# A change to a kernel

A Trainium2 kernel in raw Bass. Each change is traced through the code before it is run; then its result is given, and at the end why.

## The inputs

From the reference program:

~~~python
kernel_name = 'mk_gnn_ffn_d1_gnn_r32_29fac0'
~~~

The reference program's inputs, by name, type and shape:

~~~text
x: float32 [3125, 256]
src: int32 [50000]
dst: int32 [50000]
edge_weight: float32 [50000]
L0_gnn_W: float32 [256, 256]
L0_gnn_b: float32 [256]
L0_ffn_sW1: float32 [256, 256]
L0_ffn_sb1: float32 [256]
L0_ffn_sW2: float32 [256, 128]
L0_ffn_sb2: float32 [128]
L0_ffn_sW3: float32 [128, 256]
L0_ffn_sb3: float32 [256]
L0_ffn_eW1: float32 [4, 256, 128]
L0_ffn_eb1: float32 [4, 128]
L0_ffn_eW2: float32 [4, 128, 64]
L0_ffn_eb2: float32 [4, 64]
L0_ffn_eW3: float32 [4, 64, 256]
L0_ffn_eb3: float32 [4, 256]
L0_ffn_gW: float32 [256, 4]
L0_ffn_gb: float32 [4]
~~~

## The kernel

This version passes the check below.

~~~python
from contextlib import ExitStack
import concourse.bass as bass
from concourse import mybir
P = 128
F32 = mybir.dt.float32
BF16 = mybir.dt.bfloat16
I32 = mybir.dt.int32
ALU = mybir.AluOpType
ACT = mybir.ActivationFunctionType
AX_X = mybir.AxisListType.X
LN_EPS = 1e-5
N_NODES, N_EDGES, D = 3125, 50000, 256
KD = D // P
N_TILES = -(-N_NODES // P)
TAIL = N_NODES - (N_TILES - 1) * P
PAIR = 2 * P
N_PAIRS = N_NODES // PAIR
N_CHUNKS = -(-N_EDGES // P)
TAIL_EDGES = N_EDGES - (N_CHUNKS - 1) * P
STEP = 8
BATCH = 8
PER_PAIR = PAIR // STEP
BATCHES = PER_PAIR // BATCH
COLS = -(-N_CHUNKS // BATCH) * BATCH
MARGIN = 44
WINDOW = STEP + 2 * MARGIN
LAST_CHUNKS = N_CHUNKS - N_PAIRS * PER_PAIR
LOW = -(-MARGIN // STEP)
CARRY = STEP * (max(LOW, LAST_CHUNKS) - 1) + STEP + MARGIN
SUMS = PAIR + CARRY
E = 4
H1 = 6
GEN = 4
assert N_EDGES == N_NODES * P // STEP and COLS % GEN == 0 and SUMS <= 512
assert LOW < LAST_CHUNKS <= BATCH and CARRY >= TAIL
def build(nc, x, ends, ends_tail, wgt, wgt_tail, gnn_wt, gnn_b, sw1, ew1, b1,
          sw2, ew2, b2, sw3, ew3, b3, gate_w, gate_b, out, force_general=False):
    table = nc.dram_tensor("normalised_rows", [N_NODES, D], F32)
    with ExitStack() as ctx:
        def sb(name, shape, dt=F32):
            return ctx.enter_context(nc.sbuf_tensor(name, shape, dt))
        def bank(name):
            return ctx.enter_context(nc.psum_tensor(name, [P, 512], F32))
        def sem(name):
            return ctx.enter_context(nc.semaphore(name))
        x_sb = sb("x_sb", [P, N_TILES, D])
        xn_all = sb("xn_all", [P, N_TILES, D])
        stats0 = sb("stats0", [P, N_TILES, 6])
        mv0 = sb("mv0", [P, N_TILES, 2])
        std0 = sb("std0", [P, N_TILES])
        rstd0 = sb("rstd0", [P, N_TILES])
        row_stats = sb("row_stats", [P, PER_PAIR, 6])
        row_mv = sb("row_mv", [P, PER_PAIR, 2])
        row_std = sb("row_std", [P, PER_PAIR])
        row_rstd = sb("row_rstd", [P, PER_PAIR])
        row_shift = sb("row_shift", [P, PER_PAIR])
        shift0 = sb("shift0", [P, N_TILES])
        eps = sb("eps", [P, 1])
        ends_all = sb("ends_all", [P, COLS, 2], I32)
        src_all, dst_i = ends_all[:, :, 0], ends_all[:, :, 1]
        dst_f = sb("dst_f", [P, COLS])
        rel_all = sb("rel_all", [P, COLS])
        w_all = sb("w_all", [P, COLS])
        starts = sb("starts", [P, COLS])
        away = sb("away", [P, COLS])
        away_max = sb("away_max", [P, 1])
        farthest = sb("farthest", [1, 1])
        flag = sb("flag", [1, 1], I32)
        src_now = sb("src_now", [P, 2, PER_PAIR], I32)
        rel_now = sb("rel_now", [P, 2, PER_PAIR])
        w_now = sb("w_now", [P, 2, PER_PAIR])
        rows = sb("rows", [P, PER_PAIR, D])
        select = sb("select", [P, PER_PAIR, WINDOW])
        ident = sb("ident", [P, P])
        iota = sb("iota", [P, P])
        before = sb("before", [P, E, E])
        owner = sb("owner", [E + 1, 2, P])
        zero_l = sb("zero_l", [1, P], BF16)
        zero_r = sb("zero_r", [1, 512], BF16)
        gnn_wt_sb = sb("gnn_wt_sb", [P, KD, D])
        gnn_b_sb = sb("gnn_b_sb", [P, D])
        sw1_sb = sb("sw1_sb", [P, KD, D])
        ew1_sb = sb("ew1_sb", [P, KD, E, P])
        b1_sb = sb("b1_sb", [P, H1])
        sw2_sb = sb("sw2_sb", [P, KD, P])
        ew2_sb = sb("ew2_sb", [P, E, P])
        b2_sb = sb("b2_sb", [P, 3])
        sw3_sb = sb("sw3_sb", [P, D])
        ew3_sb = sb("ew3_sb", [P, 2, D])
        b3_sb = sb("b3_sb", [E + 1, D])
        gate_w_sb = sb("gate_w_sb", [P, KD, E])
        gate_b_sb = sb("gate_b_sb", [P, E])
        sums = [sb(f"sums{k}", [P, KD, SUMS]) for k in range(2)]
        x1 = sb("x1", [P, 2, D])
        stats = sb("stats", [P, 2, 6])
        mv = sb("mv", [P, 2, 2])
        std = sb("std", [P, 2])
        rstd = sb("rstd", [P, 2])
        xn = sb("xn", [P, 2, D])
        xt = sb("xt", [P, KD, PAIR])
        logit = sb("logit", [P, 2, E])
        top = sb("top", [P, 2])
        low = sb("low", [P, 2, E])
        ex = sb("ex", [P, 2, E])
        total = sb("total", [P, 2])
        inv = sb("inv", [P, 2])
        gate = sb("gate", [P, 2, E])
        gtop = sb("gtop", [P, 2])
        glow = sb("glow", [P, 2, E])
        gex = sb("gex", [P, 2, E])
        ahead = sb("ahead", [P, 2, E, E])
        tied = sb("tied", [P, 2, E, E])
        rank = sb("rank", [P, 2, E])
        kept = sb("kept", [P, 2, E])
        ktotal = sb("ktotal", [P, 2])
        kinv = sb("kinv", [P, 2])
        mix = sb("mix", [P, 2, E + 1])
        mix_t = sb("mix_t", [E + 1, PAIR])
        h1 = sb("h1", [P, H1, PAIR])
        h2 = sb("h2", [P, 3, PAIR])
        y = sb("y", [P, 2, D])
        agg_all = sb("agg_all", [P, KD, N_TILES * P])
        agg_ps = [ctx.enter_context(nc.psum_tensor(f"agg{k}_ps", [P, KD, 512], F32)) for k in range(2)]
        tok_ps = bank("tok_ps")
        mid_ps = bank("mid_ps")
        hid_ps = [bank(f"hid{k}_ps") for k in range(2)]
        experts2_ps, shared2_ps = hid_ps
        gen_select = select[:, :, :].rearrange("p j n -> p (j n)")[:, 0:GEN * P].rearrange(
            "p (j n) -> p j n", j=GEN)
        def by_half(t):
            return t[:, :].rearrange("p (k n) -> p k n", k=2)
        LG = 0
        MT = P
        s_x = [sem(f"s_x{g}") for g in range(7)]
        s_ends = sem("s_ends")
        s_edges = sem("s_edges")
        s_w = sem("s_w")
        s_pad = sem("s_pad")
        s_const = sem("s_const")
        s_stats0 = sem("s_stats0")
        s_var0 = sem("s_var0")
        s_std0 = sem("s_std0")
        s_rstd0 = sem("s_rstd0")
        s_shift0 = sem("s_shift0")
        s_normed = sem("s_normed")
        s_normed_v = sem("s_normed_v")
        s_row_stats = sem("s_row_stats")
        s_row_var = sem("s_row_var")
        s_row_std = sem("s_row_std")
        s_row_rstd = sem("s_row_rstd")
        s_row_shift = sem("s_row_shift")
        s_row_normed = sem("s_row_normed")
        s_edge = sem("s_edge")
        s_resid = sem("s_resid")
        s_table = sem("s_table")
        s_away = sem("s_away")
        s_away_t = sem("s_away_t")
        s_flag = sem("s_flag")
        s_src = sem("s_src")
        s_staged = sem("s_staged")
        s_rows = [sem(f"s_rows{j}") for j in range(PER_PAIR)]
        s_select = [sem(f"s_select{b}") for b in range(BATCHES)]
        s_used = [sem(f"s_used{b}") for b in range(BATCHES)]
        s_summed = sem("s_summed")
        s_copied = sem("s_copied")
        s_combined = sem("s_combined")
        steps_of_pair = (
            "lin x1 stats var std rstd xn turned xt logits h1a h1b h1 l2 h2 mix mix_turned spread mixt mixed end y "
            "logit top low ex total inv gate gtop ahead tied tied_before glow gex order rank kept "
            "ktotal kinv").split()
        s = {n: sem("ffn_" + n) for n in steps_of_pair}
        s_l1 = [sem(f"s_l1_{k}") for k in range(3)]
        s_held = {n: sem(f"s_held_{n}") for n in ("pool", "pe", "dve")}
        s_out = sem("s_out")
        s_gen_rows = [sem(f"s_gen_rows{j}") for j in range(GEN)]
        s_gen_idx = sem("s_gen_idx")
        s_gen_rel = sem("s_gen_rel")
        s_gen_sel = sem("s_gen_sel")
        s_gen_sum = sem("s_gen_sum")
        s_gen_add = sem("s_gen_add")
        groups = [(4 * g, 4) for g in range(6)] + [(N_TILES - 1, 1)]
        N_LOADS = 16
        block = ctx.enter_context(nc.Block())
        def tile_shape(tiles):
            return (2, P, PAIR) if tiles == 2 else (1, TAIL, TAIL)
        @block.sync
        def _(sp):
            sp.dma_start(ends_all[:, 0:N_CHUNKS - 1, :], ends).then_inc(s_ends, 16)
            sp.dma_start(w_all[:, 0:N_CHUNKS - 1], wgt).then_inc(s_edges, 16)
            for g, (t0, n) in enumerate(groups):
                if n == 4:
                    sp.dma_start(x_sb[:, t0:t0 + n, :],
                                 x[t0 * P:(t0 + n) * P, :].rearrange("(t p) d -> p t d", p=P)
                                 ).then_inc(s_x[g], 16)
                else:
                    sp.dma_start(x_sb[0:TAIL, t0, :], x[t0 * P:N_NODES, :]).then_inc(s_x[g], 16)
            for g, (t0, n) in enumerate(groups):
                sp.wait_ge(s_normed, g + 1)
                sp.wait_ge(s_normed_v, min(g + 1, 6))
                if n == 4:
                    sp.dma_start(table[t0 * P:(t0 + n) * P, :].rearrange("(t p) d -> p t d", p=P),
                                 xn_all[:, t0:t0 + n, :]).then_inc(s_table, 16)
                else:
                    sp.dma_start(table[t0 * P:N_NODES, :], xn_all[0:TAIL, t0, :]).then_inc(s_table, 16)
            def load(dst_ap, src_ap):
                sp.dma_start(dst_ap, src_ap).then_inc(s_w, 16)
            sp.wait_ge(s_pad, 6)
            load(gnn_b_sb[:, :], gnn_b.to_broadcast([P, D]))
            load(gnn_wt_sb[:, :, :], gnn_wt.rearrange("(k p) n -> p k n", p=P))
            load(gate_w_sb[:, :, :], gate_w.rearrange("(k p) n -> p k n", p=P))
            load(gate_b_sb[:, :], gate_b.to_broadcast([P, E]))
            load(sw1_sb[:, :, :], sw1.rearrange("(k p) n -> p k n", p=P))
            load(ew1_sb[:, :, :, :], ew1)
            for e in range(E):
                half = 64 * (e % 2)
                load(ew2_sb[:, e, half:half + 64], ew2[e])
            load(b1_sb[:, :], b1)
            load(sw2_sb[:, :, :], sw2.rearrange("(k p) n -> p k n", p=P))
            load(b2_sb[:, :], b2)
            load(sw3_sb[:, :], sw3)
            load(ew3_sb[:, :, :], ew3)
            load(b3_sb[:, :], b3)
            def store(q, tiles):
                sp.wait_ge(s["y"], q + 1)
                if tiles == 2:
                    sp.dma_start(out[bass.ds(q * PAIR, PAIR), :].rearrange("(t p) d -> p t d", p=P),
                                 y[:, :, :]).then_inc(s_out, 16)
                else:
                    sp.dma_start(out[N_PAIRS * PAIR:N_NODES, :], y[0:TAIL, 0, :]).then_inc(s_out, 16)
            with sp.Fori(0, N_PAIRS) as q:
                store(q, 2)
            store(N_PAIRS, 1)
            sp.wait_ge(s_out, 16 * (N_PAIRS + 1))
        @block.gpsimd
        def _(pool):
            pool.iota(starts[:, :], pattern=[[STEP, COLS]], base=-MARGIN, channel_multiplier=0,
                      allow_small_or_imprecise_dtypes=True).then_inc(s_const, 1)
            pool.iota(iota[:, :], pattern=[[1, P]], base=0, channel_multiplier=0,
                      allow_small_or_imprecise_dtypes=True).then_inc(s_const, 1)
            pool.memset(ident[:, :], 0.0).then_inc(s_const, 1)
            pool.memset(before[:, :, :], 1.0).then_inc(s_const, 1)
            pool.memset(owner[:, :, :], 1.0).then_inc(s_const, 1)
            pool.wait_ge(s_const, 5)
            pool.affine_select(out=ident[:, :], in_=ident[:, :], compare_op=ALU.not_equal, fill=1.0,
                               base=0, pattern=[[-1, P]], channel_multiplier=1).then_inc(s_const, 1)
            pool.affine_select(out=before[:, :, :], in_=before[:, :, :], compare_op=ALU.is_gt,
                               fill=0.0, base=0, pattern=[[1, E], [-1, E]],
                               channel_multiplier=0).then_inc(s_const, 1)
            pool.affine_select(out=owner[:, :, :], in_=owner[:, :, :], compare_op=ALU.is_ge,
                               fill=0.0, base=0, pattern=[[P, 2], [1, P]],
                               channel_multiplier=-64).then_inc(s_const, 1)
            pool.wait_ge(s_const, 8)
            pool.affine_select(out=owner[:, :, :], in_=owner[:, :, :], compare_op=ALU.is_ge,
                               fill=0.0, base=63, pattern=[[-P, 2], [-1, P]],
                               channel_multiplier=64).then_inc(s_const, 1)
            pool.wait_ge(s_src, 1)
            for j in range(PER_PAIR):
                pool.indirect_dma_start(
                    rows[:, j, :], None, x[:, :],
                    bass.IndirectOffsetOnAxis(ap=src_now[:, 0, j:j + 1], axis=0)
                ).then_inc(s_rows[j], 16)
            pool.wait_ge(s_table, 16 * len(groups))
            pool.wait_ge(s_flag, 1)
            def gather_pair(i, parity, chunks=PER_PAIR):
                pool.wait_ge(s_staged, i + 1)
                pool.sem_inc(s_held["pool"], 1)
                for j in range(chunks):
                    if j % BATCH == 0:
                        pool.wait_ge(s_used[j // BATCH], i)
                        pool.sem_inc(s_held["pool"], 1)
                    pool.indirect_dma_start(
                        rows[:, j, :], None, table[:, :],
                        bass.IndirectOffsetOnAxis(ap=src_now[:, parity, j:j + 1], axis=0)
                    ).then_inc(s_rows[j], 16)
            with pool.If(pool.value_load(flag[0:1, 0:1], min_val=0, max_val=1)):
                pool.wait_ge(s_row_normed, 1)
                with pool.Fori(0, COLS // GEN) as g:
                    pool.wait_ge(s_gen_idx, g + 1)
                    pool.sem_inc(s_held["pool"], 1)
                    for j in range(GEN):
                        pool.indirect_dma_start(
                            rows[:, j, :], None, table[:, :],
                            bass.IndirectOffsetOnAxis(ap=src_now[:, 1, j:j + 1], axis=0)
                        ).then_inc(s_gen_rows[j], 16)
            with pool.Else():
                gather_pair(1, 1)
                with pool.Fori(2, N_PAIRS, 2) as i:
                    gather_pair(i, 0)
                    gather_pair(i + 1, 1)
                gather_pair(N_PAIRS, 0, LAST_CHUNKS)
        @block.scalar
        def _(act):
            act.wait_ge(s_pad, 2)
            act.dma_start(ends_all[0:TAIL_EDGES, N_CHUNKS - 1:N_CHUNKS, :],
                          ends_tail).then_inc(s_edges, 16)
            act.dma_start(w_all[0:TAIL_EDGES, N_CHUNKS - 1:N_CHUNKS], wgt_tail).then_inc(s_edges, 16)
            act.wait_ge(s_pad, 7)
            for g, (t0, n) in enumerate(groups):
                r = P if n == 4 else TAIL
                act.wait_ge(s_var0, g + 1)
                act.activation(std0[0:r, t0:t0 + n], mv0[0:r, t0:t0 + n, 1], ACT.Sqrt,
                               bias=eps[0:r, :]).then_inc(s_std0, 1)
                act.wait_ge(s_shift0, g + 1)
                for t in range(t0, t0 + min(n, 3)):
                    last = act.activation(xn_all[0:r, t, :], x_sb[0:r, t, :], ACT.Identity,
                                          bias=shift0[0:r, t:t + 1], scale=rstd0[0:r, t:t + 1])
                last.then_inc(s_normed, 1)
            def normalise_rows(b):
                c = slice(b * BATCH, (b + 1) * BATCH)
                act.wait_ge(s_row_var, b + 1)
                act.activation(row_std[:, c], row_mv[:, c, 1], ACT.Sqrt,
                               bias=eps[:, :]).then_inc(s_row_std, 1)
                act.wait_ge(s_row_shift, b + 1)
                for j in range(b * BATCH, (b + 1) * BATCH):
                    last = act.activation(rows[:, j, :], rows[:, j, :], ACT.Identity,
                                          bias=row_shift[:, j:j + 1], scale=row_rstd[:, j:j + 1])
                last.then_inc(s_row_normed, 1)
            def copy_sums(q, parity):
                act.wait_ge(s_summed, q + 1)
                if not (isinstance(q, int) and q == 0):
                    act.wait_ge(s["lin"], q)
                act.activation(sums[parity][:, :, :], agg_ps[parity][:, :, 0:SUMS],
                               ACT.Copy).then_inc(s_copied, 1)
            def ffn(q, tiles):
                T, r, tok = tile_shape(tiles)
                first = isinstance(q, int) and q == 0
                n = q + 1
                act.wait_ge(s["var"], n)
                act.activation(std[0:r, 0:T], mv[0:r, 0:T, 1], ACT.Sqrt,
                               bias=eps[0:r, :]).then_inc(s["std"], 1)
                act.wait_ge(s["turned"], n)
                if not first:
                    act.wait_ge(s_l1[2], q)
                act.activation(xt[:, :, 0:tok], by_half(mid_ps)[:, :, 0:tok],
                               ACT.Copy).then_inc(s["xt"], 1)
                act.wait_ge(s["low"], n)
                act.activation(ex[0:r, 0:T, :], low[0:r, 0:T, :], ACT.Exp).then_inc(s["ex"], 1)
                if not first:
                    act.wait_ge(s["l2"], q)
                def relu1(k):
                    act.wait_ge(s_l1[k], n)
                    for m in (2 * k, 2 * k + 1):
                        last = act.activation(h1[:, m, 0:tok], by_half(hid_ps[k % 2])[:, m % 2, 0:tok],
                                              ACT.Relu, bias=b1_sb[:, m:m + 1])
                    last.then_inc(s[("h1a", "h1b", "h1")[k]], 1)
                relu1(0)
                act.wait_ge(s["glow"], n)
                act.activation(gex[0:r, 0:T, :], glow[0:r, 0:T, :], ACT.Exp).then_inc(s["gex"], 1)
                relu1(1)
                relu1(2)
                act.wait_ge(s["l2"], n)
                if not first:
                    act.wait_ge(s["end"], q)
                act.activation(h2[:, 0, 0:tok], shared2_ps[:, 0:tok], ACT.Relu, bias=b2_sb[:, 0:1])
                for k in range(2):
                    last = act.activation(h2[:, 1 + k, 0:tok], by_half(experts2_ps)[:, k, 0:tok],
                                          ACT.Relu, bias=b2_sb[:, 1 + k:2 + k])
                last.then_inc(s["h2"], 1)
            normalise_rows(0)
            act.wait_ge(s_flag, 1)
            with act.If(act.value_load(flag[0:1, 0:1], min_val=0, max_val=1)):
                ffn(0, 2)
                with act.Fori(1, N_PAIRS) as q:
                    ffn(q, 2)
                ffn(N_PAIRS, 1)
            with act.Else():
                for b in range(1, BATCHES):
                    normalise_rows(b)
                copy_sums(0, 0)
                ffn(0, 2)
                with act.Fori(1, N_PAIRS - 1, 2) as q:
                    copy_sums(q, 1)
                    ffn(q, 2)
                    copy_sums(q + 1, 0)
                    ffn(q + 1, 2)
                copy_sums(N_PAIRS - 1, 1)
                ffn(N_PAIRS - 1, 2)
                ffn(N_PAIRS, 1)
        @block.tensor
        def _(pe):
            pe.wait_ge(s_const, 9)
            pe.wait_ge(s_away, 1)
            pe.transpose(mid_ps[0:1, 0:P], away_max[:, :], ident[:, :]).then_inc(s_away_t, 1)
            pe.wait_ge(s_flag, 1)
            pe.wait_ge(s_pad, 7)
            def clear(parity):
                for k in range(KD):
                    pe.matmul(agg_ps[parity][:, k, 0:SUMS], zero_l[:, :], zero_r[:, 0:SUMS],
                              start=True, stop=False, skip_group_check=True)
            def add_chunk(j, parity, first_node):
                skip = max(-first_node, 0)
                for k in range(KD):
                    last = pe.matmul(agg_ps[parity][:, k, first_node + skip:first_node + WINDOW],
                                     rows[:, j, k * P:(k + 1) * P], select[:, j, skip:],
                                     start=False, stop=False, skip_group_check=True)
                return last
            def ffn(q, tiles, ready, sums_q):
                T, r, tok = tile_shape(tiles)
                first = isinstance(q, int) and q == 0
                n = q + 1
                def linear():
                    if first:
                        pe.wait_ge(s_w, 16 * N_LOADS)
                    pe.wait_ge(ready[0], ready[1])
                    if not first:
                        pe.wait_ge(s["y"], q)
                    for t in range(T):
                        for k in range(KD):
                            last = pe.matmul(tok_ps[0:r, t * D:(t + 1) * D],
                                             sums_q[:, k, t * P:t * P + r],
                                             gnn_wt_sb[:, k, :], start=(k == 0), stop=(k == KD - 1))
                    last.then_inc(s["lin"], 1)
                def turn():
                    pe.wait_ge(s["xn"], n)
                    if not first:
                        pe.wait_ge(s["mixt"], q)
                    for t in range(T):
                        for k in range(KD):
                            last = pe.transpose(mid_ps[:, k * PAIR + t * P:k * PAIR + t * P + r],
                                                xn[0:r, t, k * P:(k + 1) * P], ident[0:r, 0:r])
                    last.then_inc(s["turned"], 1)
                def logits():
                    pe.wait_ge(s["xt"], n)
                    for t in range(T):
                        for k in range(KD):
                            last = pe.matmul(mid_ps[0:r, LG + t * E:LG + (t + 1) * E],
                                             xt[:, k, t * P:t * P + r], gate_w_sb[:, k, :],
                                             start=(k == 0), stop=(k == KD - 1))
                    last.then_inc(s["logits"], 1)
                def layer1(b):
                    if b == 2:
                        pe.wait_ge(s["h1a"], n)
                    elif not first:
                        pe.wait_ge(s["h2"], q)
                    for m in (2 * b, 2 * b + 1):
                        for k in range(KD):
                            w = sw1_sb[:, k, m * P:(m + 1) * P] if m < 2 else ew1_sb[:, k, m - 2, :]
                            last = pe.matmul(by_half(hid_ps[b % 2])[:, m % 2, 0:tok], w, xt[:, k, 0:tok],
                                             start=(k == 0), stop=(k == KD - 1))
                    last.then_inc(s_l1[b], 1)
                def layer2():
                    pe.wait_ge(s["h1"], n)
                    for k in range(KD):
                        pe.matmul(shared2_ps[:, 0:tok], sw2_sb[:, k, :], h1[:, k, 0:tok],
                                  start=(k == 0), stop=(k == KD - 1))
                    for e in range(E):
                        last = pe.matmul(by_half(experts2_ps)[:, e // 2, 0:tok], ew2_sb[:, e, :],
                                         h1[:, 2 + e, 0:tok], start=(e % 2 == 0), stop=(e % 2 == 1))
                    last.then_inc(s["l2"], 1)
                def turn_gates():
                    pe.wait_ge(s["mix"], n)
                    for t in range(T):
                        last = pe.transpose(mid_ps[0:E + 1, MT + t * P:MT + t * P + r],
                                            mix[0:r, t, :], ident[0:r, 0:r])
                    last.then_inc(s["mix_turned"], 1)
                def spread():
                    pe.wait_ge(s["mixt"], n)
                    pe.wait_ge(s["x1"], n)
                    for k in range(2):
                        last = pe.matmul(by_half(tok_ps)[:, k, 0:tok], owner[:, k, :],
                                         mix_t[:, 0:tok], start=True, stop=True)
                    last.then_inc(s["spread"], 1)
                def layer3():
                    pe.wait_ge(s["mixed"], n)
                    for t in range(T):
                        o = tok_ps[0:r, t * D:(t + 1) * D]
                        c = slice(t * P, t * P + r)
                        pe.matmul(o, h2[:, 0, c], sw3_sb[:, :], start=True, stop=False)
                        for k in range(2):
                            pe.matmul(o, h2[:, 1 + k, c], ew3_sb[:, k, :], start=False, stop=False)
                        last = pe.matmul(o, mix_t[:, c], b3_sb[:, :], start=False, stop=True)
                    last.then_inc(s["end"], 1)
                return {LOW + 4: [linear], 15: [turn], 18: [logits, lambda: layer1(0)],
                        19: [lambda: layer1(1)], 20: [lambda: layer1(2)], 23: [layer2],
                        26: [turn_gates], 28: [spread], 31: [layer3]}
            def run(steps):
                for at in sorted(steps):
                    for step in steps[at]:
                        step()
            def pair(i, parity, chunks=PER_PAIR):
                first = isinstance(i, int) and i == 0
                steps = {}
                if not first:
                    alone = isinstance(i, int) and i == 1
                    steps = ffn(i - 1, 2, (s_copied, 1) if alone else (s_combined, i - 1),
                                sums[1 - parity])
                for j in range(chunks):
                    if j % BATCH == 0:
                        pe.wait_ge(s_select[j // BATCH], i + 1)
                    if not first:
                        pe.wait_ge(s_rows[j], 16 * (i + 1))
                    elif j % BATCH == 0:
                        pe.wait_ge(s_row_normed, j // BATCH + 1)
                    own = first or j >= LOW and chunks == PER_PAIR
                    last = add_chunk(j, parity if own else 1 - parity,
                                     STEP * j - MARGIN + (0 if own else PAIR))
                    if j % BATCH == BATCH - 1:
                        last.then_inc(s_used[j // BATCH], 1)
                    elif j == (LOW if chunks == PER_PAIR else chunks) - 1 and not first:
                        last.then_inc(s_summed, 1)
                    if j == 2 * BATCH and chunks == PER_PAIR:
                        if not first:
                            pe.wait_ge(s_copied, i)
                        clear(1 - parity)
                    for step in steps.pop(j, []):
                        step()
                run(steps)
            with pe.If(pe.value_load(flag[0:1, 0:1], min_val=0, max_val=1)):
                with pe.Fori(0, COLS // GEN) as g:
                    for j in range(GEN):
                        pe.wait_ge(s_gen_rows[j], 16 * (g + 1))
                    pe.sem_inc(s_held["pe"], 1)
                    with pe.Fori(0, N_TILES) as t:
                        step = g * N_TILES + t + 1
                        pe.wait_ge(s_gen_sel, step)
                        for k in range(KD):
                            for j in range(GEN):
                                last = pe.matmul(agg_ps[0][:, k, 0:P],
                                                 rows[:, j, k * P:(k + 1) * P],
                                                 gen_select[:, j, :],
                                                 start=(j == 0), stop=(j == GEN - 1))
                        last.then_inc(s_gen_sum, 1)
                run(ffn(0, 2, (s_combined, 1), sums[0]))
                with pe.Fori(1, N_PAIRS) as q:
                    run(ffn(q, 2, (s_combined, q + 1), sums[0]))
                run(ffn(N_PAIRS, 1, (s_combined, N_PAIRS + 1), sums[0]))
            with pe.Else():
                clear(0)
                pair(0, 0)
                pair(1, 1)
                with pe.Fori(2, N_PAIRS, 2) as i:
                    pair(i, 0)
                    pair(i + 1, 1)
                pair(N_PAIRS, 0, LAST_CHUNKS)
                run(ffn(N_PAIRS, 1, (s_copied, N_PAIRS), sums[1][:, :, PAIR:SUMS]))
        @block.vector
        def _(dve):
            dve.memset(ends_all[:, N_CHUNKS - 1:COLS, :], N_NODES - 1).then_inc(s_pad, 1)
            dve.memset(w_all[:, N_CHUNKS - 1:COLS], 0.0).then_inc(s_pad, 1)
            dve.memset(ew2_sb[:, :, :], 0.0).then_inc(s_pad, 1)
            dve.memset(zero_l[:, :], 0.0).then_inc(s_pad, 1)
            dve.memset(zero_r[:, :], 0.0).then_inc(s_pad, 1)
            dve.memset(mix[:, :, :], 1.0).then_inc(s_pad, 1)
            dve.memset(eps[:, :], LN_EPS).then_inc(s_pad, 1)
            def stage(i, parity, n=PER_PAIR):
                if not (isinstance(i, int) and i < 2):
                    dve.wait_ge(s_used[BATCHES - 1], i - 1)
                c = bass.ds(i * PER_PAIR, n)
                if not (isinstance(i, int) and i == 0):
                    dve.tensor_copy(src_now[:, parity, 0:n], src_all[:, c])
                dve.tensor_copy(rel_now[:, parity, 0:n], rel_all[:, c])
                dve.tensor_copy(w_now[:, parity, 0:n], w_all[:, c]).then_inc(s_staged, 1)
            def selectors(i, b, parity):
                if b == 0:
                    dve.wait_ge(s_staged, i + 1)
                if not (isinstance(i, int) and i == 0):
                    dve.wait_ge(s_used[b], i)
                for j in range(b * BATCH, (b + 1) * BATCH):
                    last = dve.tensor_scalar(select[:, j, :], iota[:, 0:WINDOW],
                                             rel_now[:, parity, j:j + 1], w_now[:, parity, j:j + 1],
                                             ALU.is_equal, ALU.mult)
                last.then_inc(s_select[b], 1)
            dve.wait_ge(s_ends, 16)
            dve.tensor_copy(src_now[:, 0, :], src_all[:, 0:PER_PAIR]).then_inc(s_src, 1)
            def statistics(g):
                t0, n = groups[g]
                r = P if n == 4 else TAIL
                dve.wait_ge(s_x[g], 16)
                for t in range(t0, t0 + n):
                    last = dve.bn_stats(stats0[0:r, t, :], x_sb[0:r, t, :])
                last.then_inc(s_stats0, 1)
                dve.wait_ge(s_stats0, g + 1)
                for t in range(t0, t0 + n):
                    last = dve.bn_aggr(mv0[0:r, t, :], stats0[0:r, t, :])
                last.then_inc(s_var0, 1)
            def reciprocals(g):
                t0, n = groups[g]
                r = P if n == 4 else TAIL
                dve.wait_ge(s_std0, g + 1)
                dve.reciprocal(rstd0[0:r, t0:t0 + n], std0[0:r, t0:t0 + n]).then_inc(s_rstd0, 1)
                dve.wait_ge(s_rstd0, g + 1)
                dve.scalar_tensor_tensor(out=shift0[0:r, t0:t0 + n], in0=mv0[0:r, t0:t0 + n, 0],
                                         scalar=-1.0, in1=rstd0[0:r, t0:t0 + n],
                                         op0=ALU.mult, op1=ALU.mult).then_inc(s_shift0, 1)
                if n == 4:
                    t = t0 + 3
                    dve.tensor_scalar(xn_all[:, t, :], x_sb[:, t, :], mv0[:, t, 0:1],
                                      rstd0[:, t:t + 1], ALU.subtract,
                                      ALU.mult).then_inc(s_normed_v, 1)
            def edge_tables():
                dve.wait_ge(s_edges, 16 * 3)
                dve.wait_ge(s_const, 9)
                dve.tensor_copy(dst_f[:, :], dst_i).then_inc(s_edge, 1)
                dve.wait_ge(s_edge, 1)
                dve.tensor_tensor(rel_all[:, :], dst_f[:, :], starts[:, :], ALU.subtract).then_inc(s_edge, 1)
                dve.wait_ge(s_edge, 2)
                dve.tensor_scalar(away[:, :], rel_all[:, :], (WINDOW - 1) / 2, None,
                                  ALU.subtract).then_inc(s_edge, 1)
                dve.wait_ge(s_edge, 3)
                dve.tensor_reduce(away_max[:, :], away[:, :], AX_X, ALU.max,
                                  apply_absolute_value=True).then_inc(s_away, 1)
            def choose_path():
                dve.wait_ge(s_away_t, 1)
                dve.tensor_reduce(farthest[:, :], mid_ps[0:1, 0:P], AX_X, ALU.max).then_inc(s_away, 1)
                dve.wait_ge(s_away, 2)
                dve.tensor_scalar(flag[:, :], farthest[:, :], -1.0 if force_general else WINDOW / 2, None,
                                  ALU.is_gt).then_inc(s_flag, 1)
            def row_statistics(b):
                c = slice(b * BATCH, (b + 1) * BATCH)
                for j in range(b * BATCH, (b + 1) * BATCH):
                    dve.wait_ge(s_rows[j], 16)
                    last = dve.bn_stats(row_stats[:, j, :], rows[:, j, :])
                last.then_inc(s_row_stats, 1)
                dve.wait_ge(s_row_stats, b + 1)
                for j in range(b * BATCH, (b + 1) * BATCH):
                    last = dve.bn_aggr(row_mv[:, j, :], row_stats[:, j, :])
                last.then_inc(s_row_var, 1)
                dve.wait_ge(s_row_std, b + 1)
                dve.reciprocal(row_rstd[:, c], row_std[:, c]).then_inc(s_row_rstd, 1)
                dve.wait_ge(s_row_rstd, b + 1)
                dve.scalar_tensor_tensor(out=row_shift[:, c], in0=row_mv[:, c, 0], scalar=-1.0,
                                         in1=row_rstd[:, c], op0=ALU.mult,
                                         op1=ALU.mult).then_inc(s_row_shift, 1)
            statistics(0)
            for g in range(1, len(groups)):
                statistics(g)
                reciprocals(g - 1)
            reciprocals(len(groups) - 1)
            edge_tables()
            stage(0, 0)
            selectors(0, 0, 0)
            row_statistics(0)
            choose_path()
            dve.wait_ge(s_flag, 1)
            def add_bias(q, tiles):
                if isinstance(q, int) and q == 0:
                    dve.wait_ge(s_w, 16 * N_LOADS)
                    dve.wait_ge(s_normed, len(groups))
                T, r, _ = tile_shape(tiles)
                xq = x_sb[0:r, bass.ds(q * 2, T), :]
                dve.tensor_tensor(xq, xq, gnn_b_sb[0:r, :].unsqueeze(1).to_broadcast([r, T, D]),
                                  ALU.add).then_inc(s_resid, 1)
            def ffn(q, tiles):
                T, r, tok = tile_shape(tiles)
                first = isinstance(q, int) and q == 0
                n = q + 1
                flat = "p t d -> p (t d)"
                def residual():
                    dve.wait_ge(s_resid, n)
                    dve.wait_ge(s["lin"], n)
                    if not first:
                        dve.wait_ge(s["y"], q)
                    dve.tensor_tensor(x1[0:r, 0:T, :], by_half(tok_ps)[0:r, 0:T, :],
                                      x_sb[0:r, bass.ds(q * 2, T), :], ALU.add).then_inc(s["x1"], 1)
                    dve.wait_ge(s["x1"], n)
                    for t in range(T):
                        last = dve.bn_stats(stats[0:r, t, :], x1[0:r, t, :])
                    last.then_inc(s["stats"], 1)
                    dve.wait_ge(s["stats"], n)
                    dve.sem_inc(s_held["dve"], 1)
                    for t in range(T):
                        last = dve.bn_aggr(mv[0:r, t, :], stats[0:r, t, :])
                    last.then_inc(s["var"], 1)
                    dve.wait_ge(s["std"], n)
                    dve.reciprocal(rstd[0:r, 0:T], std[0:r, 0:T]).then_inc(s["rstd"], 1)
                    dve.wait_ge(s["rstd"], n)
                    if not first:
                        dve.wait_ge(s["turned"], q)
                    for t in range(T):
                        last = dve.tensor_scalar(xn[0:r, t, :], x1[0:r, t, :], mv[0:r, t, 0:1],
                                                 rstd[0:r, t:t + 1], ALU.subtract, ALU.mult)
                    last.then_inc(s["xn"], 1)
                def route():
                    R = slice(0, r), slice(0, T)
                    each = [r, T, E]
                    two = [r, T, E, E]
                    def wide(v):
                        return v[R].unsqueeze(2).to_broadcast(each)
                    dve.wait_ge(s["logits"], n)
                    dve.tensor_tensor(logit[R], mid_ps[0:r, LG:LG + T * E].rearrange(
                        "p (t e) -> p t e", e=E), gate_b_sb[0:r, :].unsqueeze(1).to_broadcast(each),
                        ALU.add).then_inc(s["logit"], 1)
                    dve.wait_ge(s["logit"], n)
                    dve.tensor_reduce(top[R], logit[R], AX_X, ALU.max).then_inc(s["top"], 1)
                    dve.wait_ge(s["top"], n)
                    dve.tensor_tensor(low[R], logit[R], wide(top), ALU.subtract).then_inc(s["low"], 1)
                    dve.wait_ge(s["ex"], n)
                    dve.tensor_reduce(total[R], ex[R], AX_X, ALU.add).then_inc(s["total"], 1)
                    dve.wait_ge(s["total"], n)
                    dve.reciprocal(inv[R], total[R]).then_inc(s["inv"], 1)
                    dve.wait_ge(s["inv"], n)
                    dve.tensor_tensor(gate[R], ex[R], wide(inv), ALU.mult).then_inc(s["gate"], 1)
                    dve.wait_ge(s["gate"], n)
                    dve.tensor_reduce(gtop[R], gate[R], AX_X, ALU.max).then_inc(s["gtop"], 1)
                    a = gate[R].unsqueeze(3).to_broadcast(two)
                    b = gate[R].unsqueeze(2).to_broadcast(two)
                    dve.tensor_tensor(ahead[R], b, a, ALU.is_gt).then_inc(s["ahead"], 1)
                    dve.tensor_tensor(tied[R], b, a, ALU.is_equal).then_inc(s["tied"], 1)
                    dve.wait_ge(s["tied"], n)
                    dve.tensor_tensor(glow[R], gate[R], wide(gtop), ALU.subtract).then_inc(s["glow"], 1)
                    dve.tensor_tensor(tied[R], tied[R],
                                      before[0:r, :, :].unsqueeze(1).to_broadcast(two),
                                      ALU.mult).then_inc(s["tied_before"], 1)
                    dve.wait_ge(s["tied_before"], n)
                    dve.tensor_tensor(ahead[R], ahead[R], tied[R], ALU.add).then_inc(s["order"], 1)
                    dve.wait_ge(s["order"], n)
                    dve.tensor_reduce(rank[R], ahead[R], AX_X, ALU.add).then_inc(s["rank"], 1)
                    dve.wait_ge(s["rank"], n)
                    dve.wait_ge(s["gex"], n)
                    dve.scalar_tensor_tensor(out=kept[R], in0=rank[R], scalar=1.5, in1=gex[R],
                                             op0=ALU.is_lt, op1=ALU.mult).then_inc(s["kept"], 1)
                    dve.wait_ge(s["kept"], n)
                    dve.tensor_reduce(ktotal[R], kept[R], AX_X, ALU.add).then_inc(s["ktotal"], 1)
                    dve.wait_ge(s["ktotal"], n)
                    dve.reciprocal(kinv[R], ktotal[R]).then_inc(s["kinv"], 1)
                    dve.wait_ge(s["kinv"], n)
                    if not first:
                        dve.wait_ge(s["mix_turned"], q)
                    dve.tensor_tensor(mix[0:r, 0:T, 0:E], kept[R], wide(kinv),
                                      ALU.mult).then_inc(s["mix"], 1)
                def weigh():
                    dve.wait_ge(s["mix_turned"], n)
                    if not first:
                        dve.wait_ge(s["end"], q)
                    dve.tensor_copy(mix_t[:, 0:tok], mid_ps[0:E + 1, MT:MT + tok]).then_inc(s["mixt"], 1)
                    dve.wait_ge(s["h2"], n)
                    dve.wait_ge(s["spread"], n)
                    dve.tensor_tensor(h2[:, 1:3, 0:tok], h2[:, 1:3, 0:tok],
                                      by_half(tok_ps)[:, :, 0:tok], ALU.mult).then_inc(s["mixed"], 1)
                def finish():
                    dve.wait_ge(s["end"], n)
                    if not first:
                        dve.wait_ge(s_out, 16 * q)
                    dve.tensor_tensor(y[0:r, 0:T, :], by_half(tok_ps)[0:r, 0:T, :], x1[0:r, 0:T, :],
                                      ALU.add).then_inc(s["y"], 1)
                return {"residual": residual, "route": route, "weigh": weigh, "finish": finish}
            def pair(i, parity, next_n=PER_PAIR):
                first = isinstance(i, int) and i == 0
                if first:
                    stage(1, 1)
                    for b in range(1, BATCHES):
                        selectors(0, b, 0)
                        row_statistics(b)
                    selectors(1, 0, 1)
                    selectors(1, 1, 1)
                    add_bias(0, 2)
                    return
                steps = ffn(i - 1, 2)
                stage(i + 1, 1 - parity, next_n)
                selectors(i, 2, parity)
                if not (isinstance(i, int) and i == 1):
                    combine(i - 1, 1 - parity)
                steps["residual"]()
                selectors(i, 3, parity)
                steps["route"]()
                selectors(i + 1, 0, 1 - parity)
                if next_n == PER_PAIR:
                    selectors(i + 1, 1, 1 - parity)
                steps["weigh"]()
                add_bias(i, 2)
                steps["finish"]()
            def combine(q, parity):
                dve.wait_ge(s_copied, q + 1)
                begin = sums[parity][:, :, 0:CARRY]
                dve.tensor_tensor(begin, begin, sums[1 - parity][:, :, PAIR:SUMS],
                                  ALU.add).then_inc(s_combined, 1)
            def run(steps):
                for name in ("residual", "route", "weigh", "finish"):
                    steps[name]()
            def fetch_sums(q, n=PAIR):
                if not (isinstance(q, int) and q == 0):
                    dve.wait_ge(s["lin"], q)
                add_bias(q, 2 if n == PAIR else 1)
                dve.tensor_copy(sums[0][:, :, 0:n],
                                agg_all[:, :, bass.ds(q * PAIR, n)]).then_inc(s_combined, 1)
            with dve.If(dve.value_load(flag[0:1, 0:1], min_val=0, max_val=1)):
                dve.memset(agg_all[:, :, :], 0.0).then_inc(s_gen_add, 1)
                dve.wait_ge(s_select[0], 1)
                with dve.Fori(0, COLS // GEN) as g:
                    dve.wait_ge(s_gen_add, g * N_TILES + 1)
                    c = bass.ds(g * GEN, GEN)
                    dve.tensor_copy(w_now[:, 0, 0:GEN], w_all[:, c])
                    dve.tensor_copy(rel_now[:, 0, 0:GEN], dst_f[:, c]).then_inc(s_gen_rel, 1)
                    dve.tensor_copy(src_now[:, 1, 0:GEN], src_all[:, c]).then_inc(s_gen_idx, 1)
                    with dve.Fori(0, N_TILES) as t:
                        step = g * N_TILES + t + 1
                        dve.wait_ge(s_gen_rel, g * (N_TILES + 1) + t + 1)
                        dve.wait_ge(s_gen_add, step)
                        for j in range(GEN):
                            last = dve.tensor_scalar(gen_select[:, j, :], iota[:, :],
                                                     rel_now[:, 0, j:j + 1], w_now[:, 0, j:j + 1],
                                                     ALU.is_equal, ALU.mult)
                        last.then_inc(s_gen_sel, 1)
                        dve.wait_ge(s_gen_sel, step)
                        dve.tensor_scalar(rel_now[:, 0, 0:GEN], rel_now[:, 0, 0:GEN], float(P), None,
                                          ALU.subtract).then_inc(s_gen_rel, 1)
                        dve.wait_ge(s_gen_sum, step)
                        so_far = agg_all[:, :, bass.ds(t * P, P)]
                        dve.tensor_tensor(so_far, so_far,
                                          agg_ps[0][:, :, 0:P],
                                          ALU.add).then_inc(s_gen_add, 1)
                dve.wait_ge(s_gen_add, (COLS // GEN) * N_TILES + 1)
                fetch_sums(0)
                run(ffn(0, 2))
                with dve.Fori(1, N_PAIRS) as q:
                    fetch_sums(q)
                    run(ffn(q, 2))
                fetch_sums(N_PAIRS, TAIL)
                run(ffn(N_PAIRS, 1))
            with dve.Else():
                pair(0, 0)
                pair(1, 1)
                with dve.Fori(2, N_PAIRS - 2, 2) as i:
                    pair(i, 0)
                    pair(i + 1, 1)
                pair(N_PAIRS - 2, 0)
                pair(N_PAIRS - 1, 1, BATCH)
                add_bias(N_PAIRS, 1)
                combine(N_PAIRS - 1, 1)
                run(ffn(N_PAIRS - 1, 2))
                run(ffn(N_PAIRS, 1))
def kernel(x, src, dst, edge_weight, L0_gnn_W, L0_gnn_b, L0_ffn_sW1, L0_ffn_sb1, L0_ffn_sW2,
           L0_ffn_sb2, L0_ffn_sW3, L0_ffn_sb3, L0_ffn_eW1, L0_ffn_eb1, L0_ffn_eW2, L0_ffn_eb2,
           L0_ffn_eW3, L0_ffn_eb3, L0_ffn_gW, L0_ffn_gb):
    import numpy as np
    import concourse.bacc as bacc
    from concourse.bass_utils import run_bass_kernel_spmd
    def chunks(a):
        a = np.asarray(a)
        whole = (N_CHUNKS - 1) * P
        return a[:whole].reshape(N_CHUNKS - 1, P).T, a[whole:].reshape(TAIL_EDGES, 1)
    def row(a):
        return np.asarray(a).reshape(1, -1)
    ew1 = np.asarray(L0_ffn_eW1).reshape(E, KD, P, P).transpose(2, 1, 0, 3)
    ew3 = np.asarray(L0_ffn_eW3).reshape(2, P, D).transpose(1, 0, 2)
    b1 = np.concatenate([np.asarray(L0_ffn_sb1).reshape(2, P), np.asarray(L0_ffn_eb1)]).T
    b2 = np.concatenate([row(L0_ffn_sb2), np.asarray(L0_ffn_eb2).reshape(2, P)]).T
    b3 = np.concatenate([np.asarray(L0_ffn_eb3), row(L0_ffn_sb3)])
    ends = [np.stack(a, axis=2) for a in zip(chunks(src), chunks(dst))]
    laid = [x, *ends, *chunks(edge_weight), np.asarray(L0_gnn_W).T, row(L0_gnn_b),
            L0_ffn_sW1, ew1, b1, L0_ffn_sW2, L0_ffn_eW2, b2, L0_ffn_sW3, ew3, b3, L0_ffn_gW,
            row(L0_ffn_gb)]
    names = ["x", "ends", "ends_tail", "wgt", "wgt_tail", "gnn_wt", "gnn_b", "sw1",
             "ew1", "b1", "sw2", "ew2", "b2", "sw3", "ew3", "b3", "gate_w", "gate_b"]
    nc = bacc.Bacc("TRN2", target_bir_lowering=False, num_devices=1)
    arrays, args = {}, []
    for name, a in zip(names, laid):
        a = np.ascontiguousarray(a)
        arrays[f"in_{name}"] = a
        args.append(nc.dram_tensor(f"in_{name}", a.shape, mybir.dt.from_np(a.dtype),
                                   kind="ExternalInput").ap())
    out = nc.dram_tensor("out", (N_NODES, D), F32, kind="ExternalOutput").ap()
    build(nc, *args, out)
    return run_bass_kernel_spmd(nc, [arrays], core_ids=[0]).results[0]["out"]
~~~

## The check

Each version is built for the chip and then run in the instruction-level simulator with its race detector on. The run must end, and the outputs must be finite and agree with the reference within bounds. A version can fail by a data race, a semaphore race, a deadlock, NaN or inf, wrong values, a read of memory that it has not written, or a refusal by the build. The simulator fills memory that was never written with NaN and refuses most reads of bytes that still belong to an earlier tile.

## Change 1, to the kernel above

~~~diff
--- before.py
+++ after.py
@@ -179,6 +179,7 @@
         s_gen_sum = sem("s_gen_sum")
         s_gen_add = sem("s_gen_add")
         groups = [(4 * g, 4) for g in range(6)] + [(N_TILES - 1, 1)]
+        ROWS_AFTER = 3
         N_LOADS = 16
         block = ctx.enter_context(nc.Block())
         def tile_shape(tiles):
@@ -295,6 +296,16 @@
                           ends_tail).then_inc(s_edges, 16)
             act.dma_start(w_all[0:TAIL_EDGES, N_CHUNKS - 1:N_CHUNKS], wgt_tail).then_inc(s_edges, 16)
             act.wait_ge(s_pad, 7)
+            def normalise_rows(b):
+                c = slice(b * BATCH, (b + 1) * BATCH)
+                act.wait_ge(s_row_var, b + 1)
+                act.activation(row_std[:, c], row_mv[:, c, 1], ACT.Sqrt,
+                               bias=eps[:, :]).then_inc(s_row_std, 1)
+                act.wait_ge(s_row_shift, b + 1)
+                for j in range(b * BATCH, (b + 1) * BATCH):
+                    last = act.activation(rows[:, j, :], rows[:, j, :], ACT.Identity,
+                                          bias=row_shift[:, j:j + 1], scale=row_rstd[:, j:j + 1])
+                last.then_inc(s_row_normed, 1)
             for g, (t0, n) in enumerate(groups):
                 r = P if n == 4 else TAIL
                 act.wait_ge(s_var0, g + 1)
@@ -305,16 +316,8 @@
                     last = act.activation(xn_all[0:r, t, :], x_sb[0:r, t, :], ACT.Identity,
                                           bias=shift0[0:r, t:t + 1], scale=rstd0[0:r, t:t + 1])
                 last.then_inc(s_normed, 1)
-            def normalise_rows(b):
-                c = slice(b * BATCH, (b + 1) * BATCH)
-                act.wait_ge(s_row_var, b + 1)
-                act.activation(row_std[:, c], row_mv[:, c, 1], ACT.Sqrt,
-                               bias=eps[:, :]).then_inc(s_row_std, 1)
-                act.wait_ge(s_row_shift, b + 1)
-                for j in range(b * BATCH, (b + 1) * BATCH):
-                    last = act.activation(rows[:, j, :], rows[:, j, :], ACT.Identity,
-                                          bias=row_shift[:, j:j + 1], scale=row_rstd[:, j:j + 1])
-                last.then_inc(s_row_normed, 1)
+                if g == ROWS_AFTER:
+                    normalise_rows(0)
             def copy_sums(q, parity):
                 act.wait_ge(s_summed, q + 1)
                 if not (isinstance(q, int) and q == 0):
@@ -356,7 +359,6 @@
                     last = act.activation(h2[:, 1 + k, 0:tok], by_half(experts2_ps)[:, k, 0:tok],
                                           ACT.Relu, bias=b2_sb[:, 1 + k:2 + k])
                 last.then_inc(s["h2"], 1)
-            normalise_rows(0)
             act.wait_ge(s_flag, 1)
             with act.If(act.value_load(flag[0:1, 0:1], min_val=0, max_val=1)):
                 ffn(0, 2)
@@ -625,12 +627,13 @@
             for g in range(1, len(groups)):
                 statistics(g)
                 reciprocals(g - 1)
+                if g == ROWS_AFTER:
+                    edge_tables()
+                    stage(0, 0)
+                    selectors(0, 0, 0)
+                    row_statistics(0)
+                    choose_path()
             reciprocals(len(groups) - 1)
-            edge_tables()
-            stage(0, 0)
-            selectors(0, 0, 0)
-            row_statistics(0)
-            choose_path()
             dve.wait_ge(s_flag, 1)
             def add_bias(q, tiles):
                 if isinstance(q, int) and q == 0:
~~~

### Trace

1. The diff, hunk by hunk.
 - Hunk 1 adds the Python constant `ROWS_AFTER = 3` beside `groups`. No memory is touched.
 - Hunk 2 (scalar) defines `normalise_rows` before the group loop. Its body uses `row_std`, `row_mv`, `row_shift`, `row_rstd`, `rows`, `s_row_var`, `s_row_std`, `s_row_shift` and `s_row_normed`.
 - Hunk 3 (scalar) removes the old definition and calls `normalise_rows(0)` inside the loop, after group 3's `last.then_inc(s_normed, 1)`.
 - Hunk 4 (scalar) removes the old call in front of `act.wait_ge(s_flag, 1)`.
 - Hunk 5 (vector) moves `edge_tables()`, `stage(0, 0)`, `selectors(0, 0, 0)`, `row_statistics(0)` and `choose_path()` into the `for g in range(1, len(groups))` loop. They now follow `reciprocals(g - 1)` when g == 3, and the copies after `reciprocals(len(groups) - 1)` are gone.

2. Names and build. `ROWS_AFTER` is bound in `build` before both engine functions run, so both closures see it. `normalise_rows` is defined before its first call at g == 3, and the later call `for b in range(1, BATCHES): normalise_rows(b)` still finds it. The vector helpers `edge_tables`, `stage`, `selectors`, `row_statistics` and `choose_path` are all defined above the line `statistics(0)`. No operand, shape or dtype changes and no buffer is added, so nothing new is offered for the build to refuse.

3. Group list. `groups` has 7 entries: g = 0..5 with n = 4 and g = 6 with n = 1. The vector queue now reads:
 - statistics(0)
 - statistics(1), reciprocals(0)
 - statistics(2), reciprocals(1)
 - statistics(3), reciprocals(2)
 - edge_tables, stage(0, 0), selectors(0, 0, 0), row_statistics(0), choose_path
 - statistics(4), reciprocals(3)
 - statistics(5), reciprocals(4)
 - statistics(6), reciprocals(5)
 - reciprocals(6)

4. The first trips on both queues. For g = 0 the scalar queue waits `s_var0 >= 1`, which statistics(0) gives, then writes `std0` and raises `s_std0` to 1. It then waits `act.wait_ge(s_shift0, g + 1)`, which is `s_shift0 >= 1`. On the vector queue reciprocals(0) waits `s_std0 >= 1`, writes `rstd0`, waits for it, and raises `s_shift0` to 1. The scalar queue then makes xn tiles 0, 1, 2 and `s_normed` is 1. Trips g = 1 and g = 2 go the same way: reciprocals(1) raises `s_shift0` to 2 and reciprocals(2) raises it to 3. All three complete.

5. The moved vector work up to its first wait on the scalar engine. `dve.wait_ge(s_edges, 16 * 3)` needs one sync DMA of `wgt` and two scalar DMAs. The scalar ones are issued after `act.wait_ge(s_pad, 2)`, ahead of the group loop, so they do not depend on the moved code. `s_const >= 9` needs the nine increments on the gpsimd queue: five, three and one, all before its `s_src` wait. `s_edge` climbs 1, 2, 3 with a wait behind each value that is read next. `stage(0, 0)` writes `rel_now` and `w_now` from `rel_all` and `w_all`. The `rel_all` write is covered by `dve.wait_ge(s_edge, 2)`, met earlier on the same queue. `selectors` waits `s_staged >= 1`. Nothing blocks here.

6. `row_statistics(0)`. Each `dve.wait_ge(s_rows[j], 16)` for j = 0..7 is met by the gpsimd gathers from `x`. Those need only `s_src >= 1`, raised by the vector queue before `statistics(0)`. `s_row_stats` goes to 1 and `s_row_var` to 1. Next comes `dve.wait_ge(s_row_std, b + 1)`, that is `s_row_std >= 1`. The only increment of `s_row_std` is in `normalise_rows`: `act.activation(row_std[:, c], ...).then_inc(s_row_std, 1)`.

7. Does the scalar queue reach `normalise_rows(0)`? The call stands at the end of loop trip g == 3, so trip 3 must finish first. Trip 3 waits `s_var0 >= 4`, met by statistics(3). It writes `std0[0:128, 12:16]` and raises `s_std0` to 4. It then meets `act.wait_ge(s_shift0, g + 1)` with value 4.

8. Who raises `s_shift0` to 4? Its only increment is in `reciprocals`, one per call. The vector queue before the moved block has made calls 0, 1 and 2, because trip g of the vector loop calls `reciprocals(g - 1)`. The count is 3. Call 3 is in vector trip g == 4, behind `row_statistics(0)`. The vector helper lags the scalar loop by one group, and the same constant 3 is used on both sides.

9. The state when both stop:
 - Vector: blocked at `s_row_std >= 1`, value 0. It is released only by scalar `normalise_rows(0)`.
 - Scalar: blocked at `s_shift0 >= 4`, value 3. It is released only by vector `reciprocals(3)`.

 Each queue serves its waits in program order; the Trainium skill describes the ScalarE and VectorE queues as strict FIFO. Neither instruction can overtake its wait. No other engine increments either semaphore, so the cycle does not depend on timing.

10. The other queues at that point. Sync waits `s_normed >= 4` before the fourth table store. `s_normed` stands at 3 because trip 3 of the scalar loop never makes its tiles. Gpsimd waits `s_table >= 112` and gets at most 48. The tensor queue gets `s_away` from `edge_tables()` and does the transpose into `mid_ps`, then waits `s_flag >= 1`, which `choose_path` would raise after the blocked wait. All five queues stop.

11. Could a race be met first? The work that does run touches `rows[:, 0:8, :]`, read after its DMA semaphores; `select[:, 0:8, :]`, written with no reader yet; and `away_max`, read by the tensor engine after `s_away >= 1`. The transpose writes `mid_ps`, which nobody else uses before `choose_path`. Groups 4 to 6 of `x_sb` are only being loaded. The waits around these accesses are the same ones that stood around them before the move. No unordered pair appears before the stop.

12. Weighing. One fault is found, and it is certain on every schedule: the scalar engine in trip 3 needs `reciprocals(3)`, while the vector engine places `row_statistics(0)` ahead of it and waits there for the scalar engine. No output store is reached, so values, NaN and later races do not come into play. The forecast is a deadlock between `s_row_std` and `s_shift0`.

Verdict before the run: it deadlocks (chance of passing: 2 in 100).

### Result

The version deadlocked.

~~~text
DeadlockException: Deadlock detected!
simulate(): machine quiescent with 29 timeline(s) still parked — deadlock:
  core 0 I-1960: parked on SemWait { wait: SyncWait { sync_type: semaphore, id: 121, ant_name: Some("s_row_std"), wait_mode: sem_ge_imm, wait_value: Some(1), wait_reg: None }, receive_overhead_ns: 7 }
  core 0 I-232: parked on SemWait { wait: SyncWait { sync_type: semaphore, id: 127, ant_name: Some("s_table"), wait_mode: sem_ge_imm, wait_value: Some(112), wait_reg: None }, receive_overhead_ns: 8 }
  core 0 I-651: parked on SemWait { wait: SyncWait { sync_type: semaphore, id: 116, ant_name: Some("s_shift0"), wait_mode: sem_ge_imm, wait_value: Some(4), wait_reg: None }, receive_overhead_ns: 8 }
[cut]
~~~

## Trying a fix

Step 9 found this cycle: I-1960 is the vector wait `s_row_std` >= 1 and I-651 the scalar wait `s_shift0` >= 4, one short as step 8 counts. I-232, gpsimd's `s_table` >= 112, follows from step 10. The message is cut after these three of 29.

~~~diff
--- before.py
+++ after.py
@@ -628,5 +628,5 @@
                 statistics(g)
                 reciprocals(g - 1)
-                if g == ROWS_AFTER:
+                if g - 1 == ROWS_AFTER:
                     edge_tables()
                     stage(0, 0)
~~~

At vector g == 4, `reciprocals(3)` raises `s_shift0` to 4 before `row_statistics(0)`. Scalar trip 3 then finishes and `normalise_rows(0)` raises `s_row_std`; trip 4 next meets `reciprocals(4)`. The loop reaches g == 4, so the block runs once. `s_var0` stands at 5 earlier, but that increment follows the four counted ones on one queue. Edge tables, rows and flag keep their waits, so a hidden race seems unlikely. Chance of passing: 95 in 100.

The patched version passed the check.

The run confirms that moving the vector block to trip g == 4 removes the cycle and that no second fault was behind it on the simulated path; the patched version was not run on a chip. The patch cures the fault. It gives up one group of the vector block's advance: `statistics(4)` and `reciprocals(3)` now come first. Calling `normalise_rows(0)` after scalar trip 2 would also break the cycle.

## Why change 1 failed

Each engine meets its waits in program order, so work that another engine needs must not stand behind a wait for that engine's later work. The rule comes from the code. Those waits are in the program itself, so a chip would hang too (not run); the Trainium skill's page on debugging hangs names unsatisfiable semaphore waits as a cause. Before the change both `normalise_rows(0)` and `row_statistics(0)` stood after all seven groups.

The trace in hindsight. The forecast was right, and by the real cause. Step 8 decided it, and step 6 supplied the other half, the single source of `s_row_std`. Both hold. The result bears out step 11 to the extent that no race was reported before the stop, and the patched version passed with the rest of the change in place. None of the deciding steps rested on left-out lines or a guess.

To carry over. When a handshake between two engines is moved into their loops under one shared index, count the increments each side has issued at that point; if one loop lags by a group (`reciprocals(g - 1)`), insertion points at the end of the trips must differ by that group.
